# Loading the first head group's query, key and bias rows: issuing queue and position moved from sync to gpsimd

A Trainium2 kernel in raw Bass, reviewed for correctness before it was run.

## The reference

~~~python
import numpy as np
import jax
import jax.numpy as jnp
def _softmax(x, axis=-1):
    return jax.nn.softmax(x, axis=axis)
def _gelu(x):
    return jax.nn.gelu(x, approximate=True)
def _silu(x):
    return jax.nn.silu(x)
def _sigmoid(x):
    return jax.nn.sigmoid(x)
def _layernorm(x, axis=-1, eps=1e-05):
    m = jnp.mean(x, axis=axis, keepdims=True)
    v = jnp.var(x, axis=axis, keepdims=True)
    return (x - m) / jnp.sqrt(v + eps)
def _scatter_add(tgt, idx, src, axis=0):
    return tgt.at[idx].add(src)
def _segment_sum(src, seg, n):
    return jax.ops.segment_sum(src, seg, n)
kernel_name = 'mk_prb_d1_jaxref_r8_bf320b'
def setup_inputs(seed: int=0):
    np.random.seed(seed)
    _w = jnp.asarray
    def _L0_attn_setup():
        import jax, jax.numpy as jnp
        import numpy as np
        B, S, D, H = (2, 256, 256, 16)
        HD = D // H
        NEG = jnp.float32(-1000000000.0)
        key = jax.random.key(seed)
        ks = jax.random.split(key, 6)
        slopes = np.array([2 ** (-8.0 * (i + 1) / H) for i in range(H)], dtype=np.float32)
        return {'hidden_states': jax.random.normal(ks[0], (B, S, D), jnp.float32), 'qkv_w': jax.random.normal(ks[1], (3 * D, D), jnp.float32) * (1.0 / np.sqrt(D)), 'qkv_b': jax.random.normal(ks[2], (3 * D,), jnp.float32) * 0.01, 'out_w': jax.random.normal(ks[3], (D, D), jnp.float32) * (1.0 / np.sqrt(D)), 'out_b': jax.random.normal(ks[4], (D,), jnp.float32) * 0.01, 'alibi_slopes': jnp.asarray(slopes)}
    _L0_attn_in = _L0_attn_setup()
    def _L0_ffn_setup():
        import jax, jax.numpy as jnp
        import numpy as np
        B, S, H = (1, 128, 256)
        F = 128
        E = 16
        K = 2
        NS = 1
        ROUTE_SCALE = 1.0
        key = jax.random.key(seed)
        ks = jax.random.split(key, 8)
        def w(k, shape, fan_in):
            return jax.random.normal(k, shape, jnp.float32) * fan_in ** (-0.5)
        return {'hidden_states': jax.random.normal(ks[0], (B, S, H), jnp.float32), 'gate_w': w(ks[1], (H, E), H), 'expert_bias': jnp.zeros((E,), jnp.float32), 'shared_gate_w': w(ks[2], (H, F * NS), H), 'shared_up_w': w(ks[3], (H, F * NS), H), 'shared_down_w': w(ks[4], (F * NS, H), F * NS), 'experts_gate_up': w(ks[5], (E, H, 2 * F), H), 'experts_down': w(ks[6], (E, F, H), F)}
    _L0_ffn_in = _L0_ffn_setup()
    _d = {'L0_attn_hidden_states': _L0_attn_in['hidden_states'], 'L0_attn_qkv_w': _L0_attn_in['qkv_w'], 'L0_attn_qkv_b': _L0_attn_in['qkv_b'], 'L0_attn_out_w': _L0_attn_in['out_w'], 'L0_attn_out_b': _L0_attn_in['out_b'], 'L0_attn_alibi_slopes': _L0_attn_in['alibi_slopes'], 'L0_ffn_gate_w': _L0_ffn_in['gate_w'], 'L0_ffn_expert_bias': _L0_ffn_in['expert_bias'], 'L0_ffn_shared_gate_w': _L0_ffn_in['shared_gate_w'], 'L0_ffn_shared_up_w': _L0_ffn_in['shared_up_w'], 'L0_ffn_shared_down_w': _L0_ffn_in['shared_down_w'], 'L0_ffn_experts_gate_up': _L0_ffn_in['experts_gate_up'], 'L0_ffn_experts_down': _L0_ffn_in['experts_down']}
    _x0 = _d['L0_attn_hidden_states']
    _d['L0_attn_hidden_states'] = jax.random.normal(jax.random.fold_in(jax.random.key(seed), 1), (2, 1024, 256), dtype=_x0.dtype)
    del _x0
    return _d
def reference(L0_attn_hidden_states, L0_attn_qkv_w, L0_attn_qkv_b, L0_attn_out_w, L0_attn_out_b, L0_attn_alibi_slopes, L0_ffn_gate_w, L0_ffn_expert_bias, L0_ffn_shared_gate_w, L0_ffn_shared_up_w, L0_ffn_shared_down_w, L0_ffn_experts_gate_up, L0_ffn_experts_down):
    def _L0_attn_ref(hidden_states, qkv_w, qkv_b, out_w, out_b, alibi_slopes):
        import jax, jax.numpy as jnp
        import numpy as np
        B, S, D, H = (2, 256, 256, 16)
        HD = D // H
        NEG = jnp.float32(-1000000000.0)
        b, s, d = hidden_states.shape
        qkv = hidden_states @ qkv_w.T + qkv_b
        q, k, v = jnp.split(qkv, 3, axis=-1)
        q = q.reshape(b, s, H, HD)
        k = k.reshape(b, s, H, HD)
        v = v.reshape(b, s, H, HD)
        scale = 1.0 / np.sqrt(HD)
        scores = jnp.einsum('bqhd,bkhd->bhqk', q, k) * scale
        pos = jnp.arange(s)
        rel = (pos[None, :] - pos[:, None]).astype(jnp.float32)
        bias = alibi_slopes[:, None, None] * rel
        causal = pos[None, :] <= pos[:, None]
        scores = jnp.where(causal[None, None], scores + bias[None], NEG)
        attn = jax.nn.softmax(scores, axis=-1)
        out = jnp.einsum('bhqk,bkhd->bqhd', attn, v).reshape(b, s, d)
        out = out @ out_w.T + out_b
        return out
    def _L0_ffn_ref(hidden_states, gate_w, expert_bias, shared_gate_w, shared_up_w, shared_down_w, experts_gate_up, experts_down):
        import jax, jax.numpy as jnp
        import numpy as np
        B, S, H = (1, 128, 256)
        F = 128
        E = 16
        K = 2
        NS = 1
        ROUTE_SCALE = 1.0
        b, s, h = hidden_states.shape
        x = hidden_states.reshape(-1, h)
        T = x.shape[0]
        router_logits = (x @ gate_w).astype(jnp.float32)
        scores = jax.nn.sigmoid(router_logits)
        _, selected = jax.lax.top_k(scores + expert_bias[None, :], K)
        top_scores = jnp.take_along_axis(scores, selected, axis=1)
        top_scores = top_scores / (top_scores.sum(-1, keepdims=True) + 1e-20)
        top_scores = top_scores * ROUTE_SCALE
        shared = jax.nn.silu(x @ shared_gate_w) * (x @ shared_up_w) @ shared_down_w
        comb = jnp.zeros((T, E), jnp.float32).at[jnp.arange(T)[:, None], selected].add(top_scores)
        routed = jnp.zeros_like(x)
        for e in range(E):
            gu = x @ experts_gate_up[e]
            g, u = jnp.split(gu, 2, axis=-1)
            routed = routed + comb[:, e:e + 1] * (jax.nn.silu(g) * u @ experts_down[e])
        return (shared + routed).reshape(b, s, h)
    x = L0_attn_hidden_states
    xn = _layernorm(x, axis=-1)
    x = x + _L0_attn_ref(xn, L0_attn_qkv_w, L0_attn_qkv_b, L0_attn_out_w, L0_attn_out_b, L0_attn_alibi_slopes) + _L0_ffn_ref(xn, L0_ffn_gate_w, L0_ffn_expert_bias, L0_ffn_shared_gate_w, L0_ffn_shared_up_w, L0_ffn_shared_down_w, L0_ffn_experts_gate_up, L0_ffn_experts_down)
    return x
_drawn_inputs = setup_inputs
def setup_inputs(seed=0):
    import zlib
    import numpy as np
    out = dict(_drawn_inputs(seed))
    spreads = {'L0_ffn_expert_bias': (0.0, 0.1)}
    factors = {'L0_attn_qkv_b': 5.958, 'L0_attn_out_b': 7.617}
    for name, (base, spread) in spreads.items():
        noise = np.random.default_rng([zlib.crc32(name.encode()), seed]).standard_normal(out[name].shape)
        drawn = base * np.exp(spread * noise) if base else spread * noise
        out[name] = jnp.asarray(drawn.astype(out[name].dtype))
    for name, factor in factors.items():
        out[name] = (out[name] * factor).astype(out[name].dtype)
    return out
~~~

## The kernel before

This version passed the check below.

Parts that the change does not touch are left out, as marked.

~~~python
from contextlib import ExitStack
import numpy as np
import concourse.bass as bass
import concourse.mybir as mybir
F32 = mybir.dt.float32
F32R = mybir.dt.float32r
BF16 = mybir.dt.bfloat16
I32 = mybir.dt.int32
ALU = mybir.AluOpType
ACT = mybir.ActivationFunctionType
AX = mybir.AxisListType
P = 128
B, S, D, H = 2, 1024, 256, 16
HD = D // H
T = B * S
TT = T // P
KC = D // P
HG = 4
E, F, K_TOP = 16, 128, 2
NT = (K_TOP * T + E * (P - 1)) // P + 1
NT = -(-NT // (4 * HG)) * (4 * HG)
NTH = NT // HG
SLOTS = NT * P
NG = B * H // HG
QT = S // P
CH = 512
NEG = -1.0e30
LN_EPS = 1e-5
Q_PARTS = (0, 0, 0, 1, 1, 2)
K_PARTS = (0, 1, 2, 0, 1, 0)
AUX0 = 6 * HD
N_ALIBI = 12
N0 = AUX0 + N_ALIBI
K_MAX = N0
K_EXP = N0 + 3
N_AUX = K_EXP - AUX0
AUXP = H // 2 * N_AUX
STEPS = [(qc, kb) for qc in range(2) for kb in range(4 * qc + 4)]
NS = len(STEPS)
# ... lines 40 to 44 left out
PIECES = max_pieces()
NP = len(PIECES) + 1
NBUF = 4
RING = 6
EARLY = 3
def schedule():
# ... lines 51 to 53 left out
    for (ahead, ps), (start, end) in WINDOWS:
        cost = [(1 + PIECES[p][0]) * P * PIECES[p][2] + 200 if p < NP - 1 else 100 for p in ps]
        pieces += [(start + (end - start) * sum(cost[:n]) / sum(cost), ahead, p) for n, p in enumerate(ps)]
    pieces.sort()
    out, now = [], 0
# ... lines 59 to 66 left out
FIRST_HALF = 11
WINDOWS = [((1, range(EARLY, FIRST_HALF)), (0.0, 0.18)), ((1, range(FIRST_HALF, NP)), (0.2, 0.8)),
           ((2, range(EARLY)), (0.84, 0.98))]
OUT_AFTER = 3
ORDER = schedule()
FIRST_AT = [(q * NTH + NTH // 2) // QT for q in range(QT)]
FIRST_HEAD_AT = [NTH - QT + q for q in range(QT)]
FINAL = ([("divide", n) for n in range(2 * NG - 2)] + [("project", t) for t in range(QT)]
         + [("divide", n) for n in range(2 * NG - 2, 2 * NG)] + [("project", t) for t in range(QT, B * QT)])
BESIDE = 2 * NG - 2 + 3
SUMS_AT = BESIDE + 1
def constants():
# ... lines 79 to 95 left out
    row = np.concatenate([E - e, (e[None, :] < e[:, None]).ravel(), np.tile(P * e, E), np.repeat(np.arange(NT), E)])
# ... lines 97 to 100 left out
    return {
# ... lines 102 to 104 left out
        "c_pos": np.tile(np.concatenate([tq, tk], 1), (H // 2, 1)).astype(bf),
        "c_coef": np.tile(coef.reshape(N_AUX, 8), (H // 2, 1)),
# ... lines 107 to 109 left out
def build(nc, x, qkv_w, qkv_b, out_w, out_b, slopes, gate_w, ebias, sg_w, su_w, sd_w, e_gu, e_dn,
          c_ident, c_perm, c_bf, c_pos, c_coef, c_sel, c_row, y):
    ctx = ExitStack()
    with ctx:
        def sb(name, shape, dt=F32):
            return ctx.enter_context(nc.sbuf_tensor(name, shape, dt))
        def sem(name):
            return ctx.enter_context(nc.semaphore(name))
# ... lines 118 to 132 left out
        ps = ctx.enter_context(nc.psum_tensor("ps", [P, 8 * CH], F32))
        with nc.sbuf_tensor("xh", [P, KC, T], F32R) as xh, nc.sbuf_tensor("xl", [P, KC, T], F32R) as xl:
# ... lines 135 to 137 left out
        with ExitStack() as early:
            def tmp(name, shape, dt=F32):
                return early.enter_context(nc.sbuf_tensor(name, shape, dt))
            xn = tmp("xn", [P, TT, D])
            with ExitStack() as first:
                parts = first.enter_context(nc.sbuf_tensor("parts", [P, RING, 3, CH], BF16))
                part_r = first.enter_context(nc.sbuf_tensor("part_r", [P, 2, CH], F32))
# ... lines 145 to 183 left out
            with ExitStack() as first:
                te_h = first.enter_context(nc.sbuf_tensor("te_h", [P, 2, F], F32))
                hh = first.enter_context(nc.sbuf_tensor("hh", [P, 2, F], F32))
            with nc.sbuf_tensor("logits_t", [E, T], F32) as logits_t:
# ... lines 188 to 190 left out
            with ExitStack() as first:
                def now(name, shape, dt=F32):
                    return first.enter_context(nc.sbuf_tensor(name, shape, dt))
# ... lines 194 to 214 left out
        qkd = nc.dram_tensor("qk_parts", [2, 3, NG, HD, HG, S], BF16, kind="Internal").ap()
        auxd = nc.dram_tensor("aux_rows", [2, NG, HG, N_AUX, S], BF16, kind="Internal").ap()
        xsd = nc.dram_tensor("sorted_tokens", [SLOTS, D], F32, kind="Internal").ap()
        ysd = nc.dram_tensor("sorted_outputs", [SLOTS, D], F32, kind="Internal").ap()
# ... lines 219 to 234 left out
        s_small_h = sem("small_weights_high")
        s_small_l = sem("small_weights_low")
        s_xn = sem("tokens_normalised")
        s_xn2 = sem("last_tokens_normalised")
        s_job = sem("job_ready")
        s_hi = sem("hi_ready")
        s_free = sem("bank_freed")
        s_res = sem("parts_ready")
        s_mid = sem("mid_ready")
        s_parts = [sem(f"parts_stored{i}") for i in range(RING)]
        s_bias = sem("bias_permuted")
        s_id = sem("ident_loaded")
        s_aux = sem("aux_ready")
        s_aux2 = sem("aux_of_second_sequence_stored")
        s_auxst = sem("aux_stored")
        s_prob = sem("router_exp_ready")
        s_r = sem("router_step")
        s_picked = sem("picked_ready")
        s_rank = sem("ranks_ready")
        s_slot = sem("slots_ready")
        s_scat = sem("tokens_sorted")
        s_g1 = sem("shared_hidden_ready")
        s_th = sem("shared_tanh_ready")
        s_ta = sem("shared_step")
        s_h = sem("shared_h_ready")
        s_sh = sem("shared_out_ready")
        s_sha = sem("shared_added")
        s_xin = [sem(f"tile_loaded{i}") for i in range(4)]
        s_gu = sem("tile_gate_up_ready")
        s_tt = sem("tile_tanh_ready")
        s_tstep = sem("tile_step")
        s_hh = sem("tile_h_ready")
        s_hxt = sem("tile_transposed")
        s_hx = sem("tile_evacuated")
        s_dn = sem("tile_out_ready")
        s_yo = sem("tile_out_evacuated")
        s_ys = [sem(f"tile_out_stored{i}") for i in range(4)]
        s_ga = [sem(f"rows_gathered{i}") for i in range(4)]
        s_gw = sem("rows_weighed")
        s_gad = sem("rows_added")
        s_first = [sem(f"first_rows_loaded{n}") for n in range(NBUF)]
        s_ld = [sem(f"rows_loaded{n}") for n in range(NBUF)]
        s_vg = sem("vg_ready")
        s_fr = sem("first_max_scores_ready")
        s_ff = sem("first_max_scores_read")
        s_mxr = sem("max_scores_ready")
        s_mxf = sem("max_slot_freed")
        s_nstep = sem("neg_step")
        s_n = sem("neg_ready")
        s_nl = [sem(f"neg_loaded{p}") for p in range(2)]
        s_st = sem("scores_ready")
        s_exp = sem("exp_done")
        s_pv = sem("pv_done")
        s_ev = sem("out_evacuated")
        s_sums = [sem(f"sums_spread{i}") for i in range(3)]
        s_invs = sem("inversion_step")
        s_rec = sem("sums_inverted")
        s_invd = [sem(f"inverted_sums_in_rows{g}") for g in range(NG)]
        s_fin = sem("final_step_ready")
        s_inv = sem("final_bank_freed")
        s_y = sem("y_stored")
        block = ctx.enter_context(nc.Block())
        JOBS = ([("w", kc, c) for kc in range(KC) for c in range(3)] + [("x", n, 0) for n in range(TT // 2)]
                + [("b", 0, 0)] + [("o", oc, 0) for oc in range(2)] + [("g", n, 0) for n in range(T // CH)]
                + [("r", 0, 0)])
        for n in range(TT // 2):
            JOBS += [("qk", 2 * n % 4 + k, n // 2) for k in range(2)] + [("v", n, 0)]
        at = {kind: next(n for n, j in enumerate(JOBS) if j[0] == kind) for kind in ("x", "g")}
        X0, G0 = at["x"], at["g"]
        R0 = G0 + T // CH
        RANKS_AFTER = 7
        QKJ = [n for n, j in enumerate(JOBS) if j[0] == "qk"]
        NJ, NQK = len(JOBS), len(QKJ)
        HI_OF = [sum(j[0] in ("w", "x", "qk") for j in JOBS[:n + 1]) for n in range(NJ)]
        OUT_BANK = 3
        EXP_CREDIT, PV_CREDIT, MX_CREDIT = 3, 2, 2
        DMA = 16
        N_CONST = 10
        E_LATE = -(-(RING * 3 * CH * 2 + 2 * CH * 4) // (KC * 2 * F * 4))
        LOADS = 8
        SC = HD ** -0.5
        ROW_PIECES = [(side, t0, n) for side in range(2) for t0, n in ((0, 3), (3, 2), (5, 1), (AUX0, 0))]
        def load_piece(queue, g, piece):
            side, t0, n = ROW_PIECES[piece]
            dst, order = (q_buf, k_buf)[side][g % NBUF], (Q_PARTS, K_PARTS)[side]
            done = (s_first, s_ld)[g // NBUF][g % NBUF]
            if n == 0:
                rows = (N_ALIBI, N_AUX)[side]
                queue.dma_start(dst[AUX0:AUX0 + rows, :, :],
                                auxd[side, g:g + 1, :, 0:rows, :].rearrange("g j r s -> r (g j) s")
                                ).then_inc(done, DMA)
                return
            if side == 0:
                p0 = order[t0]
                src = qkd[0, p0:p0 + 1, g:g + 1].rearrange("n g d j s -> (g d) n j s").broadcast_to([HD, n, HG, S])
            else:
                src = qkd[1, 0:n, g:g + 1].rearrange("n g d j s -> (g d) n j s")
            queue.dma_start(dst[HD * t0:HD * (t0 + n), :, :], src).then_inc(done, DMA)
        @block.sync
        def _(sp):
            sp.dma_start(w_nat[:, :, :], qkv_w.rearrange("(c p) k -> p c k", p=P)).then_inc(s_w, DMA)
            xv = x.rearrange("b (t p) d -> p (b t) d", p=P)
            for n in range(4):
                sp.dma_start(x_sb[:, 4 * n:4 * n + 4, :], xv[:, 4 * n:4 * n + 4, :]).then_inc(s_x[n], DMA)
            for dst, src in ((cbf, c_bf), (pos_t, c_pos), (coef_t, c_coef), (sel, c_sel)):
                sp.dma_start(dst[:, :], src).then_inc(s_c, DMA)
            for half in range(2):
                heads = slopes[half * H // 2:(half + 1) * H // 2].rearrange("(h o) -> h o", o=1)
                sp.dma_start(slope_in[:, half:half + 1], heads.unsqueeze(1).broadcast_to([H // 2, N_AUX, 1])
                              ).then_inc(s_c, DMA)
            sp.dma_start(qkb_in[:, :], qkv_b[0:2 * D].rearrange("(c p) -> c p", p=P)).then_inc(s_c, DMA)
            sp.dma_start(vb[:, :], qkv_b[2 * D:3 * D].partition_broadcast(P)).then_inc(s_c, DMA)
            sp.dma_start(row[:, :], c_row.partition_broadcast(P)).then_inc(s_c, DMA)
            sp.dma_start(eb[:, :], ebias.partition_broadcast(P)).then_inc(s_c, DMA)
            sp.wait_ge(s_zero, 2)
            for oc in range(KC):
                sp.dma_start(wo_nat[:, oc, :, :, 0:HD].rearrange("p g j d -> p (g j) d"),
                              out_w[oc * P:(oc + 1) * P, :].rearrange("p (h d) -> p h d", d=HD)).then_inc(s_wo, DMA)
            sp.dma_start(wo_nat[:, :, 0, 0, HD:HD + 1].rearrange("p c o -> p (c o)"),
                          out_b.rearrange("(c p) -> p c", p=P), allow_slow_non_contiguous=True).then_inc(s_wo, DMA)
            sp.dma_start(wsd[:, :], sd_w).then_inc(s_wo, DMA)
            sp.wait_ge(s_zero, 3)
            sp.wait_ge(s_c, DMA * N_CONST)
            sp.wait_ge(s_wo, 4 * DMA)
            sp.wait_ge(s_ws, 3 * DMA)
            xz = xsd.rearrange("(p k) d -> p (k d)", p=P)
            for n in range(NT // 4):
                sp.dma_start(xz[:, n * 4 * D:(n + 1) * 4 * D], y_out[:, :, :].rearrange("p k d -> p (k d)")
                             ).then_inc(s_clear, DMA)
            for n in range(4):
                side, half = n // 2, n % 2
                sp.wait_ge(s_aux, n + 1)
                sp.dma_start(auxd[side, 2 * half:2 * half + 2].rearrange("g j r s -> (g j r) s"),
                             aux[:, n, :]).then_inc(s_auxst, DMA)
            sp.wait_ge(s_job, G0)
            sp.wait_ge(s_auxst, 4 * DMA)
            sp.dma_start(w_dn[:, :, :], e_dn.rearrange("e f d -> f e d")).then_inc(s_wdn, DMA)
            sp.dma_start(w_gu[:, E_LATE:, :, :], e_gu[E_LATE:].rearrange("e (c p) f -> p e c f", p=P)
                         ).then_inc(s_wgu, DMA)
            for i in range(NQK):
                _, fc, tc = JOBS[QKJ[i]]
                side, g0 = fc // 2, tc // 2 * 4 + fc % 2 * 2
                cols = slice(tc % 2 * CH, (tc % 2 + 1) * CH)
                sp.wait_ge(s_res, i + 1)
                sp.dma_start(qkd[side, :, g0:g0 + 2, :, :, cols].rearrange("n g d j s -> (g d j) n s"),
                             parts[:, i % RING, :, :]).then_inc(s_parts[i % RING], DMA)
            for i, stored in enumerate(s_parts):
                sp.wait_ge(stored, DMA * len(range(i, NQK, RING)))
            sp.dma_start(w_gu[:, 0:E_LATE, :, :], e_gu[0:E_LATE].rearrange("e (c p) f -> p e c f", p=P)
                         ).then_inc(s_wgu, DMA)
            sp.wait_ge(s_scat, K_TOP * TT * DMA)
            def load_tile(k, u):
                sp.dma_start(x_in[:, u, :], xsd[bass.ds(k * P, P), :]).then_inc(s_xin[u], DMA)
            def store_tile(k, u):
                sp.wait_ge(s_yo, k + 1)
                sp.dma_start(ysd[bass.ds(k * P, P), :], y_out[:, u, :]).then_inc(s_ys[u], DMA)
            for k in range(4):
                load_tile(k, k)
            sp.wait_ge(s_g1, 4)
            sp.wait_ge(s_free, NJ)
            for piece in range(LOADS):
                load_piece(sp, 0, piece)
            def store_neg(g, par):
                sp.wait_ge(s_n, g + 1)
                for r in range(3):
                    sp.dma_start(q_buf[g % NBUF][N0 + r:N0 + r + 1, :, :].rearrange("o j (t c) -> o (j t) c", c=P),
                                 nr[:, par, r, :]).then_inc(s_nl[par], DMA)
            def next_tile(k, u):
                sp.wait_ge(s_hxt, k - 3)
                load_tile(k, u)
            for k in range(4, 7):
                next_tile(k, k % 4)
            for k in range(NT - 8):
                next_tile(k + 7, (k + 3) % 4)
                store_tile(k, k % 4)
                if k < (NBUF - 1) * LOADS:
                    load_piece(sp, 1 + k // LOADS, k % LOADS)
            next_tile(NT - 1, 3)
            for k in range(NT - 8, NT):
                store_tile(k, k % 4)
            store_neg(0, 0)
            for side in range(2):
                sp.dma_start(auxd[side, NG // 2:].rearrange("g j r s -> (g j r) s"),
                             auxd[side, 0:NG // 2].rearrange("g j r s -> (g j r) s")).then_inc(s_aux2, DMA)
            sp.wait_ge(s_aux2, 2 * DMA)
            for g in range(NG):
                if g + 1 < NG:
                    store_neg(g + 1, (g + 1) % 2)
                if g + NBUF < NG:
                    sp.wait_ge(s_st, (g + 1) * (HG * NS))
                    for piece in range(LOADS):
                        load_piece(sp, g + NBUF, piece)
            for g in range(NG):
                sp.wait_ge(s_rec, max(0, g - (NG - 3)) + 1)
                for k in range(3):
                    sp.dma_start(inv[HG * k:HG * (k + 1), g, :].rearrange("j (c s) -> j c s", s=HG * S // P),
                                 sums_p[:, k, g, :]).then_inc(s_invd[g], DMA)
            yv = y.rearrange("b (t p) d -> p (b t) d", p=P)
            for t in range(TT):
                sp.wait_ge(s_inv, FINAL.index(("project", t)) + 1)
                sp.dma_start(yv[:, t, :], x_sb[:, t, :]).then_inc(s_y, DMA)
            sp.wait_ge(s_y, DMA * TT)
        @block.gpsimd
        def _(pool):
            g_ = nc.gpsimd
            step = [0]
            def link(ins):
                ins.then_inc(s_setup, 1)
                step[0] += 1
                pool.wait_ge(s_setup, step[0])
            g_.memset(y_out[:, :, :], 0.0).then_inc(s_zero, 1)
            g_.memset(wo_nat[:, :, :, :, :], 0.0).then_inc(s_zero, 1)
            g_.memset(eps_t[:, :], LN_EPS).then_inc(s_zero, 1)
            g_.memset(token[:, 0:1], 0.0).then_inc(s_pv, PV_CREDIT)
            g_.memset(token[:, 1:2], 0.0).then_inc(s_ev, 1)
            link(g_.memset(vg[:, :, :, :, :], 0.0))
            link(g_.memset(vg[:, :, :, :, HD:HD + 1], 1.0))
            pool.wait_ge(s_c, DMA * N_CONST)
            g_.tensor_copy(qkb_row[:, :].rearrange("p (g d j) -> p g j d", j=HG, d=HD),
                           qkb_in[:, :].rearrange("p (g j d) -> p g j d", j=HG, d=HD)).then_inc(s_bias, 1)
            link(g_.tensor_copy(sl[:, 0, :], slope_in[:, :]))
            link(g_.tensor_tensor(slr[:, 1, :], slope_in[:, :], sl[:, 0, :], ALU.subtract))
            link(g_.tensor_copy(sl[:, 1, :], slr[:, 1, :]))
            link(g_.tensor_tensor(slr[:, 2, :], slr[:, 1, :], sl[:, 1, :], ALU.subtract))
            link(g_.tensor_copy(sl[:, 2, :], slr[:, 2, :]))
            for side in range(2):
                c = coef_t[:, 4 * side:4 * side + 4]
                link(g_.tensor_scalar(cq[:, side, :], sl[:, 0, :], c[:, 0:1], c[:, 3:4], ALU.mult, ALU.add))
                for k in (1, 2):
                    link(g_.tensor_scalar(slr[:, 0, :], sl[:, k, :], c[:, k:k + 1], None, ALU.mult))
                    link(g_.tensor_tensor(cq[:, side, :], cq[:, side, :], slr[:, 0, :], ALU.add))
            for n in range(4):
                side, half = n // 2, n % 2
                g_.tensor_scalar(aux[:, n, :], pos_t[:, side * S:(side + 1) * S], cq[:, side, half:half + 1], None,
                                ALU.mult).then_inc(s_aux, 1)
            pool.wait_ge(s_slot, 1)
            pool.wait_ge(s_clear, NT // 4 * DMA)
            for t in range(TT):
                for k in range(K_TOP):
                    g_.indirect_dma_start(out=xsd, out_offset=bass.IndirectOffsetOnAxis(ap=slot_i[:, k, t:t + 1], axis=0),
                                          in_=xn[:, t, :], in_offset=None).then_inc(s_scat, DMA)
            def copy_v(g, par):
                g_.tensor_copy(vg[:, par, :, :, 0:HD],
                               v_sb[:, bass.ds(g, 1), :, :].rearrange("p g t (j d) -> p (g t) j d", d=HD)
                               ).then_inc(s_vg, 1)
            pool.wait_ge(s_free, NJ)
            copy_v(0, 0)
            copy_v(1, 1)
            for u in range(4):
                pool.wait_ge(s_ys[u], NT // 4 * DMA)
            pool.wait_ge(s_sha, TT // 2)
            def copy_next(g):
                pool.wait_ge(s_pv, PV_CREDIT + (g + 1) * NS)
                copy_v(g + 2, g % 2)
            def gather(n):
                t, k = n // K_TOP, n % K_TOP
                g_.indirect_dma_start(out=yg[:, n % 4, :], out_offset=None, in_=ysd,
                                      in_offset=bass.IndirectOffsetOnAxis(ap=slot_i[:, k, t:t + 1], axis=0)
                                      ).then_inc(s_ga[n % 4], DMA)
            for n in range(3):
                gather(n)
            for n in range(K_TOP * TT):
                if n == K_TOP * TT // 2:
                    copy_next(0)
                if n + 3 < K_TOP * TT:
                    if n >= 1:
                        pool.wait_ge(s_gad, n)
                    gather(n + 3)
                t, k = n // K_TOP, n % K_TOP
                pool.wait_ge(s_ga[n % 4], DMA * (n // 4 + 1))
                g_.tensor_scalar(yg[:, n % 4, :], yg[:, n % 4, :], gates[:, k, t:t + 1], None, ALU.mult
                                 ).then_inc(s_gw, 1)
                pool.wait_ge(s_gw, n + 1)
                if n >= 1:
                    pool.wait_ge(s_gad, n)
                g_.tensor_tensor(x_sb[:, t, :], x_sb[:, t, :], yg[:, n % 4, :], ALU.add).then_inc(s_gad, 1)
            def spread_sums(g, spread):
                pool.wait_ge(s_ev, g * 2 + 3)
                pool.dma_start(sums[:, 0, bass.ds(g, 1), :].rearrange("p g s -> p (g s)"),
                               ot[HD::32, bass.ds(g, 1), :].rearrange("j g (c s) -> j (g c) s", s=HG * S // P)
                               ).then_inc(spread, DMA)
            copy_next(1)
            for g in range(NG - 2):
                if g >= 2:
                    copy_next(g)
                spread_sums(g, s_sums[0])
            for g in range(NG - 2, NG):
                spread_sums(g, s_sums[g - (NG - 3)])
        @block.scalar
        def _(act):
            sc = nc.scalar
            act.dma_start(ident[:, :], c_ident).then_inc(s_id, DMA)
            act.dma_start(perm[:, :], c_perm).then_inc(s_id, DMA)
            act.dma_start(gw[:, :, :], gate_w.rearrange("(c p) e -> p c e", p=P)).then_inc(s_ws, DMA)
            act.dma_start(ws[:, :, 0, :], sg_w.rearrange("(c p) f -> p c f", p=P)).then_inc(s_ws, DMA)
            act.dma_start(ws[:, :, 1, :], su_w.rearrange("(c p) f -> p c f", p=P)).then_inc(s_ws, DMA)
            def high(n):
                kind, a, b = JOBS[n]
                src = bank(n % 8)
                if kind in ("w", "x", "qk", "r"):
                    act.wait_ge(s_job, n + 1)
                if kind == "w":
                    sc.activation(wh[:, a, b * D:(b + 1) * D], src[:, 0:D], ACT.Copy,
                                  scale=SC if b == 0 else 1.0).then_inc(s_hi, 1)
                elif kind == "x":
                    dst = xh[:, :, 2 * a * P:(2 * a + 2) * P].rearrange("p c (t n) -> p t c n", n=P)
                    sc.activation(dst, src.rearrange("p (t c n) -> p t c n", t=2, c=KC), ACT.Copy).then_inc(s_hi, 1)
                elif kind == "r":
                    sc.activation(prob[:, :, :], src[:, 0:TT * E].rearrange("p (t e) -> p t e", e=E), ACT.Exp,
                                  scale=-1.0).then_inc(s_prob, 1)
                elif kind == "qk":
                    i = QKJ.index(n)
                    if i == 0:
                        act.wait_ge(s_qkb, 2)
                    if i >= RING:
                        act.wait_ge(s_parts[i % RING], DMA * (i // RING))
                    sc.activation(parts[:, i % RING, 0, :], src, ACT.Identity, bias=qkb[:, a:a + 1]).then_inc(s_hi, 1)
                    if i:
                        middle(i - 1)
            def middle(i):
                act.wait_ge(s_free, QKJ[i] + 1)
                sc.activation(parts[:, i % RING, 1, :], part_r[:, i % 2, :], ACT.Copy).then_inc(s_mid, 1)
            act.wait_ge(s_zero, 3)
            for q in range(4):
                act.wait_ge(s_var, 4 * q + 4)
                sc.activation(std[:, 4 * q:4 * q + 4], mv[:, 4 * q:4 * q + 4, 1], ACT.Sqrt, bias=eps_t[:, :]
                              ).then_inc(s_std, 1)
                if q == 0:
                    for n in range(X0):
                        high(n)
            for q in (2, 3):
                act.wait_ge(s_shift, q - 1)
                for t in range(4 * q, 4 * q + 4):
                    sc.activation(xn[:, t, :], x_sb[:, t, :], ACT.Identity, bias=shift[:, t:t + 1],
                                  scale=rstd[:, t:t + 1]).then_inc(s_xn2, 1)
            act.wait_ge(s_ws, 3 * DMA)
            sc.activation(gwh[:, :, :], gw[:, :, :], ACT.Copy).then_inc(s_small_h, 1)
            sc.activation(wsh[:, :, :, :], ws[:, :, :, :], ACT.Copy).then_inc(s_small_h, 1)
            for n in range(X0, G0):
                high(n)
            for n in range(G0, NJ):
                high(n)
            middle(NQK - 1)
            for c in range(4):
                act.wait_ge(s_g1, c + 1)
                if c >= 2:
                    act.wait_ge(s_h, c - 1)
                sc.activation(th[:, c % 2, :], bank(2 * c), ACT.Tanh, scale=0.5).then_inc(s_th, 1)
            def evacuate_tokens(k):
                act.wait_ge(s_hxt, k + 1)
                sc.activation(hx[:, (k + 1) % 2, 1:, :], bank((k + 1) % 2)[:, P:(1 + KC) * P].rearrange(
                    "p (c n) -> p c n", n=P), ACT.Copy).then_inc(s_hx, 1)
            def tile_tanh(k, v):
                act.wait_ge(s_gu, k + 1)
                sc.activation(te_h[:, v, :], bank(2 + v, F), ACT.Tanh, scale=0.5).then_inc(s_tt, 1)
            def tile_step(k, u, left):
                act.wait_ge(s_hxt, k + 4)
                c1 = 1 + KC if left > 3 else 1
                sc.activation(hx[:, u % 2, 0:c1, :], bank(u % 2)[:, 0:c1 * P].rearrange("p (c n) -> p c n", n=P),
                              ACT.Copy).then_inc(s_hx, 1)
                if left > 2:
                    tile_tanh(k + 2, u % 2)
            for k in range(2):
                evacuate_tokens(k)
            for k in range(2):
                tile_tanh(k, k)
            evacuate_tokens(2)
            with act.Fori(0, HG - 1) as j:
                for u in range(NTH):
                    tile_step(j * NTH + u, u, NT)
            for u in range(NTH):
                tile_step(NT - NTH + u, u, NTH - u)
            act.wait_ge(s_ev, 1)
            sc.activation(token[:, 3:4], token[:, 1:2], ACT.Exp).then_inc(s_exp, EXP_CREDIT)
            def exps(g, s, par):
                qc, kb = STEPS[s]
                lo = max(0, kb * P - qc * CH)
                for j in range(HG):
                    n = HG * s + j
                    act.wait_ge(s_st, g * (HG * NS) + n + 1)
                    if j == 0 and g * NS + s >= 4:
                        act.wait_ge(s_pv, PV_CREDIT + g * NS + s - 3)
                    sc.activation(pt[:, s % 4, j, lo:CH], bank(n % 3)[:, lo:CH], ACT.Exp).then_inc(s_exp, 1)
            def evacuate(g, qc):
                if g == 0 and qc == 0:
                    for stored in s_ys:
                        act.wait_ge(stored, NT // 4 * DMA)
                act.wait_ge(s_pv, PV_CREDIT + g * NS + (4 if qc == 0 else NS))
                sc.activation(ot[:, bass.ds(g, 1), qc * CH:(qc + 1) * CH].rearrange("p g s -> p (g s)"),
                              bank(OUT_BANK), ACT.Copy).then_inc(s_ev, 1)
            def pair(g):
                for s in range(2 * NS):
                    par, st = s // NS, s % NS
                    exps(g + par, st, par)
                    if st == 4:
                        evacuate(g + par, 0)
                    if s == NS:
                        evacuate(g, 1)
                evacuate(g + 1, 1)
            for g in range(0, NG, 2):
                pair(g)
        @block.vector
        def _(dve):
            v = nc.vector
            v.memset(mx[:, :, :], 0.0).then_inc(s_mxf, MX_CREDIT)
            def statistics(q):
                dve.wait_ge(s_x[q], DMA)
                for t in range(4 * q, 4 * q + 4):
                    v.bn_stats(stats[:, t, :], x_sb[:, t, :]).then_inc(s_ln, 1)
                for t in range(4 * q, 4 * q + 4):
                    dve.wait_ge(s_ln, t + 1)
                    v.bn_aggr(mv[:, t, :], stats[:, t, :]).then_inc(s_var, 1)
# ... lines 647 to 657 left out
            def last_part(i):
                dve.wait_ge(s_mid, i + 1)
                v.tensor_tensor(parts[:, i % RING, 2, :], part_r[:, i % 2, :], parts[:, i % RING, 1, :],
                                ALU.subtract).then_inc(s_res, 1)
            def low(n):
# ... lines 663 to 689 left out
                elif kind == "qk":
                    i = QKJ.index(n)
                    dve.wait_ge(s_hi, HI_OF[n])
                    if i >= 2:
                        dve.wait_ge(s_res, i - 1)
                    v.scalar_tensor_tensor(part_r[:, i % 2, :], src, qkb[:, a:a + 1], parts[:, i % RING, 0, :],
                                           ALU.add, ALU.subtract).then_inc(s_free, 1)
                    if i:
# ... lines 698 to 774 left out
            for n in range(G0, NJ):
                low(n)
                if n == QKJ[-1]:
                    last_part(NQK - 1)
            def add_shared(n):
                dve.wait_ge(s_sh, n + 1)
# ... lines 781 to 796 left out
            def tile_hidden(k, w):
# ... lines 798 to 801 left out
                v.scalar_tensor_tensor(hh[:, w, :], te_h[:, w, :], 0.5, ps[:, (2 + w) * CH + F:(2 + w) * CH + 2 * F],
                                       ALU.mult, ALU.mult).then_inc(s_hh, 1)
            def tile_step(k, u, left, stored):
                dve.wait_ge(s_dn, k + 1)
                if stored is not None:
                    dve.wait_ge(s_ys[u], stored)
                v.tensor_copy(y_out[:, u, :], bank(4 + u % 2, D)).then_inc(s_yo, 1)
                if left > 2:
# ... lines 810 to 814 left out
            def tile_steps(j, first, last):
                k = j * NTH
                for u in range(NTH):
                    stored = (j * (NTH // 4) + u // 4) * DMA
                    tile_step(k + u, u % 4, NTH - u if last else NT, None if first and u < 4 else stored)
                    for q in range(QT):
                        if (FIRST_HEAD_AT if first else FIRST_AT)[q] == u:
# ... lines 822 to 878 left out
            dve.wait_ge(s_gad, K_TOP * TT)
            for m, (kind, n) in enumerate(FINAL):
                if m == SUMS_AT:
                    invert(NG - 1, NG)
# ... lines 883 to 889 left out
        def _(pe):
            te = nc.tensor
            def split_product(out, sides, first=True, last=True):
                ops = [(l, r) for (ah, al, bh, bl) in sides for l, r in ((al, bh), (ah, bl), (ah, bh))]
                for k, (l, r) in enumerate(ops):
                    ins = te.matmul(out, l, r, start=k == 0, stop=k == len(ops) - 1)
                return ins
            def rank():
# ... lines 898 to 910 left out
            pe.wait_ge(s_id, 2 * DMA)
            for n, (kind, a, b) in enumerate(JOBS):
                out = bank(n % 8)
                if n >= 8:
# ... lines 915 to 933 left out
                elif kind == "g":
# ... lines 935 to 937 left out
                    ops = [(l, r) for c in range(KC)
                           for l, r in ((gwl[:, c, :], xl[:, c, ts]), (gwh[:, c, :], xl[:, c, ts]),
                                        (gwl[:, c, :], xh[:, c, ts]), (gwh[:, c, :], xh[:, c, ts]))]
                    for k, (l, r) in enumerate(ops):
                        ins = te.matmul(out[0:E, :], l, r, start=k == 0, stop=k == len(ops) - 1)
                elif kind == "r":
                    pe.wait_ge(s_free, n)
# ... lines 945 to 966 left out
            for c in range(4):
                t = slice(c * CH, (c + 1) * CH)
                pe.wait_ge(s_free, max(n for n in range(NJ) if n % 8 in (2 * c, 2 * c + 1)) + 1)
                for k in range(2):
                    ins = split_product(bank(2 * c + k), [(wsh[:, m, k, :], wsl[:, m, k, :], xh[:, m, t], xl[:, m, t])
                                                          for m in range(KC)])
                ins.then_inc(s_g1, 1)
                if c:
                    shared_down(c - 1)
# ... lines 976 to 1004 left out
            def first_scores(j, q, n, first):
                if first and n == 0:
                    pe.wait_ge(s_first[0], LOADS * DMA)
                if not (first and n == 0):
                    pe.wait_ge(s_ff, n)
# ... lines 1010 to 1100 left out
            def pair(g, last):
                beside = 0
                for par in range(2):
                    pe.wait_ge(s_nl[par], (g // 2 + 1) * (3 * DMA))
                    pe.wait_ge(s_vg, g + par + 1)
                    for kind, a, b in [(*x, 0)[:3] for x in ORDER]:
# ... lines 1107 to 1115 left out
                        elif kind == "max" and not (last and a + par > 1):
                            n = g + par + a
                            if b == 0:
                                pe.wait_ge((s_first, s_ld)[n // NBUF][n % NBUF], LOADS * DMA)
                            max_scores(n, n % 2, b)
                for s in (NS - 2, NS - 1):
                    weigh(g + 1, s, 1)
                return beside
            pe.wait_ge(s_first[1], LOADS * DMA)
            for p in range(EARLY):
                max_scores(1, 1, p)
            for g in range(0, NG, 2):
                beside = pair(g, g == NG - 2)
            for m in range(beside, len(FINAL)):
                final(m)
NAMES = {
# ... lines 1132 to 1136 left out
def kernel(**inputs):
# ... lines 1138 to 1142 left out
    args = [nc.dram_tensor(k, a.shape, mybir.dt.from_np(a.dtype), kind="ExternalInput").ap()
            for k, a in arrays.items()]
    out = nc.dram_tensor("y", (B, S, D), F32, kind="ExternalOutput").ap()
# ... lines 1146 to 1148 left out
~~~

## The change

The eight row loads that fill `q_buf[0]` and `k_buf[0]` for head group 0 move from the sync queue to the gpsimd queue. Sync can then go straight from its first four expert tiles to the steady stream of tile loads and stores. On gpsimd the loads follow the existing waits on stored tiles and the shared expert. Explicit waits on `s_g1`, `s_auxst` and every `s_parts` semaphore replace the ordering that the sync queue's program order used to give.

~~~diff
--- before.py
+++ after.py
@@ -391,10 +391,8 @@
             for k in range(4):
                 load_tile(k, k)
             sp.wait_ge(s_g1, 4)
             sp.wait_ge(s_free, NJ)
-            for piece in range(LOADS):
-                load_piece(sp, 0, piece)
             def store_neg(g, par):
                 sp.wait_ge(s_n, g + 1)
                 for r in range(3):
                     sp.dma_start(q_buf[g % NBUF][N0 + r:N0 + r + 1, :, :].rearrange("o j (t c) -> o (j t) c", c=P),
@@ -482,8 +480,14 @@
             copy_v(1, 1)
             for u in range(4):
                 pool.wait_ge(s_ys[u], NT // 4 * DMA)
             pool.wait_ge(s_sha, TT // 2)
+            pool.wait_ge(s_g1, 4)
+            pool.wait_ge(s_auxst, 4 * DMA)
+            for i, stored in enumerate(s_parts):
+                pool.wait_ge(stored, DMA * len(range(i, NQK, RING)))
+            for piece in range(LOADS):
+                load_piece(pool, 0, piece)
             def copy_next(g):
                 pool.wait_ge(s_pv, PV_CREDIT + (g + 1) * NS)
                 copy_v(g + 2, g % 2)
             def gather(n):
~~~

## The check

The check is the build for the chip, then a run in the instruction-level simulator with its race detector on. The run must end, and the outputs must be finite and agree with the reference within bounds. The ways it can end:

A. it passes
B. a data race: two accesses to the same memory (SBUF, PSUM or DRAM) that nothing orders, a PSUM bank conflict among them
C. a semaphore race: a wait that different increments can meet, or an increment or clear that is not ordered with a wait and can change what the wait sees
D. deadlock or hang: instructions wait on each other for ever, whether the build finds the cycle, the simulator stops, or the run times out
E. NaN or inf turns up in an output or on the way
F. wrong values: finite, but they differ from the reference by more than the check allows
G. a read of memory that was never written or still holds another tile's data, or an access out of bounds
H. the build refuses the kernel: no space, an operand or instruction that the hardware rules do not allow, or a check of the builder such as low-precision accumulation
I. the chip stops the program with an error

## The review, before the run

**Sources and destinations.** The loads read `qkd` and `auxd`. On sync, program order after the `s_parts` and `s_auxst` waits covered them. On gpsimd the new lines `pool.wait_ge(s_auxst, 4 * DMA)` and `pool.wait_ge(stored, DMA * len(range(i, NQK, RING)))` cover the same writes. Reuse of the buffers' memory was guarded by `s_g1` and `s_free`. Gpsimd waits `s_free >= NJ` before `copy_v(0, 0)`, and `s_g1 >= 4` is added. No race appears here.

**Sync side.** `s_g1` and `s_free` are still waited on before the group 1 to 3 loads. Those loads use other buffers and never depended on group 0's load. This is safe.

**Semaphore counts.** `s_first[0]` still gets `LOADS` = 8 increments of 16, all from one queue. The reader waits for `LOADS * DMA` = 128. The count is right and no other increment can satisfy it.

**Operands.** `load_piece` only uses `queue.dma_start` without transpose or cast. gpsimd may issue such a copy.

**Position, the least trusted place.** The new loads sit behind `for u in range(4): pool.wait_ge(s_ys[u], NT // 4 * DMA)`.
- `K_TOP * T + E * (P - 1)` = 4096 + 2032 = 6128, so `NT` = 48 and `NTH` = 12.
- Each wait is therefore for 12 * 16 = 192, and only `store_tile` increments these semaphores, once per tile. Gpsimd passes only after all 48 expert tiles have been stored.

**Who needs group 0 earlier.** PE's `first_scores` has `if first and n == 0: pe.wait_ge(s_first[0], LOADS * DMA)`. These first maximum scores run beside the expert tiles. On the vector engine, `tile_steps` contains `for q in range(QT): if (FIRST_HEAD_AT if first else FIRST_AT)[q] == u`.
- `FIRST_HEAD_AT` is `[NTH - QT + q]` = 4..11. The first head's scores are thus consumed from step 4 of the first trip of twelve tiles.
- Later trips use `FIRST_AT` = 0, 2, 3, 5, 6, 8, 9, 11.
- PE's tile loop is not shown, but the vector schedule fixes the order. If PE ran the scores after the tiles, the vector engine would stall on `s_fr` inside its tile loop and stop evacuating tiles.

**The cycle.**
1. PE stops around the fifth tile of the first trip, waiting for `s_first[0] >= 128`.
2. With PE stopped, `s_dn` and `s_hxt` stop. The vector engine's `dve.wait_ge(s_dn, k + 1)` or its wait for the first scores holds, so `s_yo` stops.
3. Sync then holds in `next_tile` or in `store_tile`'s `sp.wait_ge(s_yo, k + 1)`. Only a handful of tiles are stored, so each `s_ys[u]` stands at about 16 to 32 against 192.
4. Gpsimd never passes its `s_ys` waits, never issues `load_piece(pool, 0, piece)`, and `s_first[0]` stays 0.

Nothing else increments `s_first[0]`. In sync's tile loop `load_piece(sp, 1 + k // LOADS, k % LOADS)` starts at group 1. In the old version sync issued group 0 right after the first four tile loads, which needed no finished tile. The added waits concern only whether the rows are ready to read and whether the buffers' memory may be reused. They do not address the earlier waits in front of them.

**Other outcomes considered.** No read of unwritten rows happens, because PE blocks on the semaphore first. Values and finiteness cannot be judged, because the run never reaches the output stores. Shapes and space are unchanged, so a build refusal is unlikely unless a builder check finds the cycle, which is still D.

Chances: A 2%, B 1%, C 1%, D 94%, E 0%, F 0%, G 1%, H 1%, I 0%.

Forecast: D

## The result

The version deadlocked.

~~~text
DeadlockException: Deadlock detected!
simulate(): machine quiescent with 18 timeline(s) still parked — deadlock:
  core 0 I-1166: parked on SemWait { wait: SyncWait { sync_type: semaphore, id: 159, ant_name: Some("tile_transposed"), wait_mode: sem_ge_reg, wait_value: None, wait_reg: Some("Activation_tmp_1163") }, receive_overhead_ns: 8 }
  core 0 I-1168: parked on DeviceAcquire { device: Engine { engine: Activation, component: WAIT_STAGE }, role: OTHER, parts: DeviceParts { mask: 65535, mode: 0 } }
  core 0 I-1170: parked on DeviceAcquire { device: Engine { engine: Activation, component: WAIT_STAGE }, role: OTHER, parts: DeviceParts { mask: 65535, mode: 0 } }
  core 0 I-178: parked on SemWait { wait: SyncWait { sync_type: semaphore, id: 159, ant_name: Some("tile_transposed"), wait_mode: sem_ge_imm, wait_value: Some(9), wait_reg: None }, receive_overhead_ns: 0 }
  core 0 I-2548: parked on SemWait { wait: SyncWait { sync_type: semaphore, id: 182, ant_name: Some("first_max_scores_ready"), wait_mode: sem_ge_imm, wait_value: Some(1), wait_reg: None }, receive_overhead_ns: 7 }
  core 0 I-2550: parked on DeviceAcquire { device: Engine { engine: DVE, component: WAIT_STAGE }, role: OTHER, parts: DeviceParts { mask: 65535, mode: 0 } }
  core 0 I-4194: parked on DeviceAcquire { device: Engine { engine: PE, component: WAIT_STAGE }, role: OTHER, parts: DeviceParts { mask: 65535, mode: 0 } }
  core 0 I-4194: parked on SemWait { wait: SyncWait { sync_type: semaphore, id: 173, ant_name: Some("first_rows_loaded0"), wait_mode: sem_ge_imm, wait_value: Some(128), wait_reg: None }, receive_overhead_ns: 29 }
  core 0 I-4195: parked on DeviceAcquire { device: Engine { engine: PE, component: WAIT_STAGE }, role: OTHER, parts: DeviceParts { mask: 65535, mode: 0 } }
  core 0 I-4197: parked on DeviceAcquire { device: Engine { engine: PE, component: WAIT_STAGE }, role: OTHER, parts: DeviceParts { mask: 65535, mode: 0 } }
  core 0 I-4199: parked on DeviceAcquire { device: Engine { engine: PE, component: WAIT_STAGE }, role: OTHER, parts: DeviceParts { mask: 65535, mode: 0 } }
  core 0 I-4200: parked on DeviceAcquire { device: Engine { engine: PE, component: WAIT_STAGE }, role: OTHER, parts: DeviceParts { mask: 65535, mode: 0 } }
  core 0 I-4202: parked on DeviceAcquire { device: Engine { engine: PE, component: WAIT_STAGE }, role: OTHER, parts: DeviceParts { mask: 65535, mode: 0 } }
  core 0 I-645: parked on SemWait { wait: SyncWait { sync_type: semaphore, id: 163, ant_name: Some("tile_out_stored0"), wait_mode: sem_ge_imm, wait_value: Some(192), wait_reg: None }, receive_overhead_ns: 8 }
[cut]
~~~

## The repair

A later version passed the same check. Against the failing version:

~~~diff
--- before.py
+++ after.py
@@ -472,27 +472,27 @@
                     g_.indirect_dma_start(out=xsd, out_offset=bass.IndirectOffsetOnAxis(ap=slot_i[:, k, t:t + 1], axis=0),
                                           in_=xn[:, t, :], in_offset=None).then_inc(s_scat, DMA)
             def copy_v(g, par):
                 g_.tensor_copy(vg[:, par, :, :, 0:HD],
                                v_sb[:, bass.ds(g, 1), :, :].rearrange("p g t (j d) -> p (g t) j d", d=HD)
                                ).then_inc(s_vg, 1)
             pool.wait_ge(s_free, NJ)
             copy_v(0, 0)
             copy_v(1, 1)
-            for u in range(4):
-                pool.wait_ge(s_ys[u], NT // 4 * DMA)
-            pool.wait_ge(s_sha, TT // 2)
             pool.wait_ge(s_g1, 4)
             pool.wait_ge(s_auxst, 4 * DMA)
             for i, stored in enumerate(s_parts):
                 pool.wait_ge(stored, DMA * len(range(i, NQK, RING)))
             for piece in range(LOADS):
                 load_piece(pool, 0, piece)
+            for u in range(4):
+                pool.wait_ge(s_ys[u], NT // 4 * DMA)
+            pool.wait_ge(s_sha, TT // 2)
             def copy_next(g):
                 pool.wait_ge(s_pv, PV_CREDIT + (g + 1) * NS)
                 copy_v(g + 2, g % 2)
             def gather(n):
                 t, k = n // K_TOP, n % K_TOP
                 g_.indirect_dma_start(out=yg[:, n % 4, :], out_offset=None, in_=ysd,
                                       in_offset=bass.IndirectOffsetOnAxis(ap=slot_i[:, k, t:t + 1], axis=0)
                                       ).then_inc(s_ga[n % 4], DMA)
             for n in range(3):
~~~

## Which parts matter

Each of these was run through the same check:

- only the part of the repair at lines 481 to 483 (from `for u in range(4):`) of the failing version: produced NaN or inf ("NonfiniteError: sorted_outputs has 32768 nan elements, 100% of the runs that the gather moves")
- only the part of the repair at lines 490 to 490 (from `def copy_next(g):`) of the failing version: deadlocked, as before

## Why

**The fault.** The eight loads of group 0's rows were placed on gpsimd behind the `s_ys` waits, which cannot be met until those loads have run. In gpsimd's code order:

1. `for u in range(4):` with `pool.wait_ge(s_ys[u], NT // 4 * DMA)`
2. `pool.wait_ge(s_sha, TT // 2)`
3. the new waits on `s_g1`, `s_auxst` and `s_parts`
4. `load_piece(pool, 0, piece)`, the only source of increments on `s_first[0]`

**The arithmetic.** `K_TOP * T + E * (P - 1)` is 6128, so `NT` is 48 and `NTH` is 12. Each `s_ys[u]` wait asks for 12 * 16 = 192. That means every tile of slot `u` must be stored.

On PE, `first_scores` waits `pe.wait_ge(s_first[0], LOADS * DMA)`, which is 128, for its first call. On the vector engine, `FIRST_HEAD_AT` begins at `NTH - QT` = 4, so the first scores are wanted at step 4 of the first trip of twelve tiles.

**How the message comes about.**
- PE is parked on `first_rows_loaded0` at 128. Its later instructions queue behind that wait.
- The vector engine is parked on `first_max_scores_ready` at 1, which PE would raise.
- A wait on `tile_transposed` at 9 is parked. Among the printed lines only sync's `sp.wait_ge(s_hxt, k - 3)` with k = 12 has that value. It is reached in sync's loop at `k` = 5, after the stores of tiles 0 to 4. Slot 0 has then been stored twice (tiles 0 and 4), so `s_ys[0]` can reach only 32.
- I-645 is parked on `tile_out_stored0` at 192. This is gpsimd's first `s_ys` wait, and the loads stand after it.
- The scalar engine is parked on `tile_transposed` with a register value, as in its `Fori` loop.

PE waits for gpsimd's loads, gpsimd waits for sync's stores, and sync and the vector engine wait for PE.

**The repair.** It has two halves. The first removes the `s_ys` and `s_sha` waits from in front of the loads. That breaks the cycle, because the waits still ahead of the loads (the last of them on `s_free`, `s_g1`, `s_auxst` and `s_parts`) need no finished tile. The second puts the same waits back after the loads, before any `gather`.

The runs of the parts show that both halves are needed:
- With only the removal, the kernel no longer deadlocked but produced NaN: "sorted_outputs has 32768 nan elements, 100% of the runs that the gather moves". The count is 128 * 256, one whole gather. Without the waits, gpsimd gathered from `ysd` before the tiles were stored.
- With only the re-added waits, it deadlocked as before, because the early copies still stood in front of the loads.

Together they cure the fault by restoring a correct order; they do not just silence the check. The added waits on `s_g1`, `s_auxst` and `s_parts`, and the removal on sync, stay in the passing version and did not by themselves cause the hang.

**Not settled.** The position of the `s_sha` wait was not tested apart from the `s_ys` waits. PE's tile loop is not printed, and the tool output is cut. Leaving the loads on sync, as in the version before, also passed.

## On a chip

A hang is to be expected on a chip too: the cycle lies in the kernel's own semaphore waits and each engine's program order, not in a rule of the checker. The Trainium skill's "Debugging Trainium Hangs" names an unsatisfiable set of semaphore waits as a cause of kernel hangs, and says that the run ends in an execution timeout. No run on a chip is shown.

## The review in hindsight

The review was right, in letter and in mechanism. The deciding step was to ask what stands in front of the moved loads and not only whether their sources are ready. It worked out that `NT // 4 * DMA` is 192, so that gpsimd passes "only after all 48 expert tiles have been stored", and set this against PE's wait for 128 on `s_first[0]`.

PE's tile loop is not printed. The review closed that gap from the vector engine's side: `FIRST_HEAD_AT` gives 4 to 11, so the first scores are consumed inside the first trip whatever PE's order is. The tool confirms it with the vector engine parked on `first_max_scores_ready`.

Two details were left loose. The review allowed sync to hold in `next_tile` or in `store_tile`; the parked value 9 points to `next_tile` with k = 12. Its estimate that `s_ys[u]` stands at about 16 to 32 agrees with the count of five stores. Neither affects the forecast.

## What to carry to other kernels

When an operation moves to another engine's queue, list every wait that already stands in front of its new place, and ask whether any of them needs something the operation itself feeds. Readiness waits added beside it say nothing about that. Where an earlier wait closes a cycle, check whether the moved operation itself relies on that wait before placing it below the operation, and keep it in front of every access it protects: here, dropping the waits outright turned the deadlock into NaN.
